# A change to a kernel

A Trainium2 kernel in raw Bass. Each change is traced through the code before it is run; then its result is given, and at the end why.

## The inputs

The reference program's inputs, by name, type and shape:

~~~text
x: float32 [4, 512, 512]
ctx_2048: float32 [4, 512, 512]
itok_BxS_13_99985: int32 [4, 512]
L0_attn_W_qkv: float32 [1536, 512]
L0_attn_W_out: float32 [512, 512]
L0_xattn_gamma: float32 []
L0_ffn_w_gate: float32 [2048, 512]
L0_ffn_w_up: float32 [2048, 512]
L0_ffn_w_down: float32 [512, 2048]
L1_attn_Wq: float32 [512, 512]
L1_attn_bq: float32 [512]
L1_attn_Wk: float32 [512, 512]
L1_attn_bk: float32 [512]
L1_attn_Wv: float32 [512, 512]
L1_attn_bv: float32 [512]
L1_attn_Wo: float32 [512, 512]
L1_attn_bo: float32 [512]
L1_ffn_gate_W_packed: int32 [4096, 256]
L1_ffn_gate_scales: float32 [4096, 16]
L1_ffn_up_W_packed: int32 [4096, 256]
L1_ffn_up_scales: float32 [4096, 16]
L1_ffn_down_W_packed: int32 [512, 2048]
L1_ffn_down_scales: float32 [512, 128]
~~~

## The kernel

This version passes the check below. Parts that the changes do not touch are left out, as marked.

~~~python
from contextlib import ExitStack
import concourse.bass as bass
import numpy as np
from concourse import mybir
F32, F16, BF16 = mybir.dt.float32, mybir.dt.float16, mybir.dt.bfloat16
I32 = mybir.dt.int32
ALU, ACT, AX = mybir.AluOpType, mybir.ActivationFunctionType, mybir.AxisListType
P = 128
NB, S, D = 4, 512, 512
TOK = NB * S
NT = TOK // P
TB = S // P
# ... lines 13 to 19 left out
class Core:
# ... lines 21 to 34 left out
    def sem(self, name):
        self.count += 1
        sem = self.sems.enter_context(self.nc.semaphore(f"{name}_{self.count}"))
# ... lines 38 to 66 left out
def split_from_dram(core, jobs, run=None):
# ... lines 68 to 104 left out
def layernorm(core, transpose=True, even_odd=False, out=None):
# ... lines 106 to 171 left out
class Attention:
    HU = 8
    def __init__(self, units, key_tiles, keys, dv, scale, causal, rows, shift_row):
        self.units, self.key_tiles, self.keys, self.dv, self.scale, self.causal = units, key_tiles, keys, dv, scale, causal
# ... lines 176 to 181 left out
def attention(core, cfg, q_stacks, k_stacks, v_hi, v_lo, v_at, prepare, finish, scratch, mask=None, mask_t=None):
    nc, HU, KT = core.nc, cfg.HU, cfg.n_kt
    U, dv1, keys, NG = cfg.units, cfg.dv + 1, cfg.keys, len(cfg.max_groups)
# ... lines 185 to 204 left out
    part_full, part_free = core.sem("part_full"), core.sem("part_free")
    core.prepared, core.part_full, core.part_free = prepared, part_full, part_free
    core.o, core.scores_done, core.exp_done, core.o_done = o, scores_done, exp_done, o_done
    core.values_used = lambda u: (pv_done, HU * (u + 1) + CREDIT)
    core.heads_scored = lambda u, half: KT * (HU * u + HALF * (half + 1))
    core.exps_before_finish = lambda u: KT * (HU * (u + 1) + (2 if u + 1 < U else 0)) + CREDIT_S
    n_prep = prepare["loads"]
    last_shift = (cfg.shift_row, cfg.shift_row + 2)
    on = lambda u: 0 <= u < U
    preparing = lambda step: step < U and prepare["per_head"]
# ... lines 215 to 218 left out
        earlier = [k for k in same if k < t]
# ... lines 220 to 222 left out
    def before(u, h, n=1):
        return (u - 1, h - n + HU) if isinstance(h, int) and h < n else (u, h - n)
    def extent(qt):
        return (qt + 1) * P if cfg.causal else keys
    with nc.Block() as block:
        @block.tensor
        def _(pe):
# ... lines 230 to 274 left out
            def slot(step, i, j):
                h, half = 2 * i + j, 0 if isinstance(i, int) else 1
                m, c = step - 1, step - 2
                for part in range(2):
                    if on(c):
                        exp_scores(c, h, j, tile_halves[part])
                    if on(m):
# ... lines 282 to 284 left out
                if on(c) and not (c == 0 and isinstance(h, int) and h == 0):
                    values(*before(c, h), 1 - j)
            def begin_half(step, half):
                m, c = step - 1, step - 2
                if on(m):
                    pe.wait_ge(prepared[m % 2][half], 16 * n_prep * (m // 2 + 1))
                if on(c):
                    pe.wait_ge(rows_loaded[c % 2][half], 32 * (c // 2 + 1))
            def end_half(step, half):
                m = step - 1
                if on(m):
                    pe.wait_ge(ring_free, ring_use(m, HALF * (half + 1), half) + 2)
                    nc.tensor.transpose(ring[0][0:HALF * TB, 0:P], top[m % 2][:, half * HALF * TB:(half + 1) * HALF * TB],
                                        core.ident[:]).then_inc(ring_full, 2)
            for step in range(U + 2):
                begin_half(step, 0)
                for j in range(2):
                    slot(step, 0, j)
                if on(step - 3):
                    finish["tensor"](pe, step - 3)
                for j in range(2):
                    slot(step, 1, j)
                end_half(step, 0)
                begin_half(step, 1)
                with pe.Fori(2, HU // 2) as i:
                    for j in range(2):
                        slot(step, i, j)
                end_half(step, 1)
            values(U - 1, HU - 1, 1)
            finish["tensor"](pe, U - 1)
        @block.scalar
        def _(act):
            act.sem_inc(exp_done, CREDIT_S)
            def exps(c, h, j, tiles):
                n = HU * c + h
                act.wait_ge(lo_done, n + 1)
                for t in tiles:
                    kn, w = cfg.key_tiles[t], BANK - cfg.q_from[t]
                    act.wait_ge(scores_done, KT * n + t + 1)
                    nc.scalar.activation(p_exp[j][0:kn, cfg.offset[t]:cfg.offset[t] + w],
                                         s_banks[t % n_s][0:kn, 0:w], ACT.Exp,
                                         scale=cfg.scale).then_inc(exp_done, 1)
            def slot(step, i, j):
                h, half = 2 * i + j, 0 if isinstance(i, int) else 1
                if on(step - 2):
                    exps(step - 2, h, j, tile_halves[0])
                if preparing(step):
                    prepare["scalar"](act, step, i, j, HU * step + h, part_bank)
                if on(step - 2):
                    exps(step - 2, h, j, tile_halves[1])
            for step in range(U + 2):
                if not (on(step - 2) or preparing(step)):
                    continue
                for j in range(2):
                    slot(step, 0, j)
                if on(step - 3):
                    finish["scalar"](act, step - 3)
                for j in range(2):
                    slot(step, 1, j)
                with act.Fori(2, HU // 2) as i:
                    for j in range(2):
                        slot(step, i, j)
            finish["scalar"](act, U - 1)
        @block.vector
        def _(dve):
            dve.sem_inc(ring_free, CREDIT)
            dve.sem_inc(part_free, 1)
            dve.sem_inc(o_done, CREDIT)
            kmax = max(cfg.key_tiles)
            def split_hi(n, j):
                dve.wait_ge(exp_done, KT * (n + 1) + CREDIT_S)
                dve.wait_ge(pv_done, n + 1)
                nc.vector.tensor_copy(p_hi[j][0:kmax, :], p_exp[j][0:kmax, :]).then_inc(hi_done, 1)
            def normalise(u, h, j):
                n = HU * u + h
                acc = o_banks[j][:, 0:TB * dv1].rearrange("p (t e) -> p t e", t=TB)
                r = r_sum[:, TB * j:TB * (j + 1)]
                dve.wait_ge(pv_done, n + 1 + CREDIT)
                nc.vector.reciprocal(r, acc[:, :, cfg.dv]).then_inc(r_done, 1)
                dve.wait_ge(r_done, n + 1)
                per = D // cfg.dv // HU
                dst = o[:].rearrange("p (t d) -> p t d", t=TB)[:, :, ds((u % per) * HU * cfg.dv + h * cfg.dv, cfg.dv)]
                nc.vector.tensor_tensor(dst, acc[:, :, 0:cfg.dv], r.unsqueeze(2).to_broadcast([P, TB, cfg.dv]),
                                        ALU.mult).then_inc(o_done, 1)
            def maxima(u, h, n, groups):
                for g in groups:
                    qts = cfg.max_groups[g]
                    dve.wait_ge(ring_full, n + g + 1)
                    w, k = extent(qts[0]), len(qts)
                    nc.vector.tensor_reduce(top[u % 2][:, ds(h * TB + qts[0], k)],
                                            ring[g % 2][:, 0:k * w].rearrange("p (q k) -> p q k", q=k), AX.X,
                                            ALU.max).then_inc(ring_free, 1)
            def slot(step, i, j):
# ... lines 378 to 394 stand in the diff
                    return
                dve.wait_ge(ring_full, ring_use(m, HALF * (half + 1), half) + 2)
                if m >= 1:
                    dve.wait_ge(rows_loaded[(m - 1) % 2][half], 32 * ((m - 1) // 2 + 1))
                nc.vector.tensor_scalar(neg_hi[half][:], ring[0][0:HALF * TB, 0:P], -1.0, None,
                                        ALU.mult).then_inc(neg_hi_done, 1)
                dve.wait_ge(neg_hi_done, 2 * m + half + 1)
                nc.vector.scalar_tensor_tensor(neg_lo[half][:], ring[0][0:HALF * TB, 0:P], -1.0, neg_hi[half][:],
                                               ALU.mult, ALU.subtract).then_inc(neg_lo_done, 1)
                dve.wait_ge(neg_lo_done, 2 * m + half + 1)
                dve.sem_inc(ring_free, 2)
            for step in range(U + 2):
                for j in range(2):
                    slot(step, 0, j)
                if on(step - 3):
                    finish["vector"](dve, step - 3)
                for j in range(2):
                    slot(step, 1, j)
                end_half(step, 0)
                with dve.Fori(2, HU // 2) as i:
# ... lines 415 to 421 stand in the diff
        @block.gpsimd
        def _(pool):
            pool.sem_inc(lo_done, CREDIT)
            pool.sem_inc(pv_done, CREDIT)
            kmax = max(cfg.key_tiles)
            def slot(step, i, j):
                h = 2 * i + j
                if on(step - 2):
                    pool.wait_ge(hi_done, HU * (step - 2) + h + 1)
                    nc.gpsimd.tensor_tensor(p_lo[j][0:kmax, :], p_exp[j][0:kmax, :], p_hi[j][0:kmax, :],
                                            ALU.subtract).then_inc(lo_done, 1)
                if preparing(step) and "gpsimd" in prepare:
                    prepare["gpsimd"](pool, step, i, j)
            for step in range(U + 2):
                if not (on(step - 2) or (preparing(step) and "gpsimd" in prepare)):
                    continue
                with pool.Fori(0, HU // 2) as i:
                    for j in range(2):
                        slot(step, i, j)
        @block.sync
        def _(sp):
            for step in range(U + 2):
                m = step - 1
                for half in range(2):
                    if on(m):
                        sp.wait_ge(neg_lo_done, 2 * m + half + 1)
                        heads = slice(half * HALF * BANK, (half + 1) * HALF * BANK)
                        for r, part in enumerate((neg_hi, neg_lo)):
                            row = q_stacks[-1][m % 2][cfg.shift_row + r:cfg.shift_row + r + 1, heads]
                            sp.dma_start(row.rearrange("o (k n) -> o k n", k=HALF * TB), part[half][:]
                                         ).then_inc(rows_loaded[m % 2][half], 16)
                    if step < U:
                        prepare["sync"](sp, step, half)
PARTS3 = ((0, 0), (0, 1), (1, 0))
def product(nc, out, lhs, rhs, chunks=DC, more=False):
    for c in range(chunks):
        for n, (a, b) in enumerate(PARTS3):
            last = nc.tensor.matmul(out, lhs(a, c), rhs(b, c), start=(c == 0 and n == 0),
                                    stop=(c == chunks - 1 and n == 2 and not more))
    return last
def output_projection(core, cfg, wo, ot, bias=None):
    nc = core.nc
    flipped, hi_done, lo_done, product_done, added = (
        core.sem(n) for n in ("o_flipped", "ot_hi_done", "ot_lo_done", "out_done", "out_added"))
    per = D // cfg.dv // cfg.HU
    ends = lambda u: (u + 1) % per == 0
    def tensor(pe, u):
        if not ends(u):
            return
# ... lines 471 to 476 stand in the diff
                                           core.ident[:])
            last.then_inc(flipped, 1)
        pe.wait_ge(lo_done, DC * (b + 1))
        for t in range(TB):
            product(nc, core.psum[t][:], lambda a, c: ot[a][:, c * S + t * P:c * S + (t + 1) * P],
                    lambda a, c: wo[a][:, c * D:(c + 1) * D]).then_inc(product_done, 1)
        pe.wait_ge(added, TB * (b + 1))
    def scalar(act, u):
        if not ends(u):
            return
        b = u // per
        if b:
            act.wait_ge(product_done, TB * b)
        for c in range(DC):
            act.wait_ge(flipped, DC * b + c + 1)
            nc.scalar.copy(ot[0][:, c * S:(c + 1) * S], core.psum[c][:]).then_inc(hi_done, 1)
    def vector(dve, u):
        if not ends(u):
            return
        b = u // per
        for c in range(DC):
            dve.wait_ge(hi_done, DC * b + c + 1)
            nc.vector.tensor_tensor(ot[1][:, c * S:(c + 1) * S], core.psum[c][:], ot[0][:, c * S:(c + 1) * S],
                                    ALU.subtract).then_inc(lo_done, 1)
        if bias is not None:
            for t in range(TB):
                xt = core.x[:, (b * TB + t) * D:(b * TB + t + 1) * D]
                nc.vector.tensor_tensor(xt, xt, bias[:], ALU.add).then_inc(core.bias_added, 1)
            dve.wait_ge(core.bias_added, TB * (b + 1))
        for t in range(TB):
            xt = core.x[:, (b * TB + t) * D:(b * TB + t + 1) * D]
            dve.wait_ge(product_done, TB * b + t + 1)
            nc.vector.tensor_tensor(xt, core.psum[t][:], xt, ALU.add).then_inc(added, 1)
        dve.wait_ge(added, TB * (b + 1))
    return dict(tensor=tensor, scalar=scalar, vector=vector)
def stack_loads(core, cfg, q_stack, k_stack, scratch_hi, scratch_lo, runs):
    def load(sp, u, half, sem):
        heads = slice(half * cfg.HU // 2, (half + 1) * cfg.HU // 2)
        view = lambda part, k: part[u, (2 * half + k) * P:(2 * half + k + 1) * P, :].rearrange("(h r) n -> r h n", r=32)
        stack = lambda tile, n: tile[u % 2][32 * n:32 * n + 32, :].rearrange("r (h n) -> r h n", h=cfg.HU)[:, heads, :]
        for n, (qp, kp) in enumerate(((scratch_hi, scratch_hi), (scratch_lo, scratch_hi), (scratch_hi, scratch_lo))):
            sp.dma_start(stack(q_stack, n), view(qp, 0)).then_inc(sem, 16)
            for col, tok, count in runs:
                sp.dma_start(stack(k_stack, n)[:, :, col:col + count], view(kp, 1)[:, :, tok:tok + count]).then_inc(sem, 16)
    return load
def parts_to_stacks(core, part, scratch, stored, load, sp, u, half):
    for n, dram in enumerate(scratch):
        sp.dma_start(dram[u, 2 * half * P:2 * (half + 1) * P, :].rearrange("(m p) n -> p m n", p=P),
                     part[n][:, 2 * half * S:2 * (half + 1) * S].rearrange("p (m n) -> p m n", m=2)).then_inc(stored, 16)
    sp.wait_ge(stored, 64 * u + 32 * (half + 1))
    if u >= 2:
        sp.wait_ge(core.scores_done, core.heads_scored(u - 2, half))
    load(sp, u, half, core.prepared[u % 2][half])
def causal_attention(core, wqkv_t, wout_t, mask_dram, scratch_hi, scratch_lo):
    nc = core.nc
    DH, H, WC = 32, 16, 3 * D
    with ExitStack() as scope:
        sb = lambda name, cols, dt, rows=P: core.sbuf(scope, name, cols, dt, rows)
        w = [sb("wqkv", DC * WC, F16) for _ in range(2)]
        wo = [sb("wout", DC * D, F16) for _ in range(2)]
        split_from_dram(core, [(wqkv_t, w[0], w[1]), (wout_t, wo[0], wo[1])])
        cfg = Attention(2 * NB, [P] * TB, S, DH, DH ** -0.5, True, (96,), 96)
        HU = cfg.HU
        VT = HU * (DH + 1)
        VU = TB * VT
        q_stack = [sb("q_stack", HU * S, F16) for _ in range(2)]
        k_stack = [sb("k_stack", HU * S, F16) for _ in range(2)]
        v_hi, v_lo = sb("v_hi", 3 * VU, F16), sb("v_lo", 3 * VU, F16)
        part = [sb("qk_part", 4 * S, F16) for _ in range(2)]
        ot = [sb("ot", DC * S, F16) for _ in range(2)]
        masks = [sb("mask", P, F16) for _ in range(2)]
        set_, mask_loaded = core.sem("ones_set"), core.sem("mask_loaded")
        with nc.Block() as block:
            @block.vector
            def _(dve):
                for tile, value in ((v_hi, 1.0), (v_lo, 0.0)):
                    nc.vector.memset(tile[:], value).then_inc(set_, 1)
                for b in range(2):
                    nc.vector.memset(k_stack[b][96:98, :], 1.0).then_inc(set_, 1)
                dve.wait_ge(set_, 4)
# ... lines 557 to 566 left out
        def tensor(pe, u, i, j, n, bank):
            b, g = divmod(u, 2)
            pe.wait_ge(core.part_free, n + 1)
# ... lines 570 to 589 left out
        def vector(dve, u, i, j, n, bank):
            whole, hi, lo = operands(u, i, j, bank)
            dve.wait_ge(part_done, n + 1)
            nc.vector.tensor_tensor(lo, whole, hi, ALU.subtract).then_inc(core.part_free, 1)
        def sync(sp, u, half):
            sp.wait_ge(core.part_free, HU * u + (half + 1) * HU // 2 + 1)
# ... lines 596 to 600 left out
def split_tiles(core, name, pieces, width, shape=None, store=None):
# ... lines 602 to 648 left out
    DH, HU = 64, 8
# ... lines 650 to 683 left out
        cfg = Attention(NB, [P] * TB, S, DH, DH ** -0.5, False, (P, DH + 1), DH + 1)
# ... lines 685 to 774 left out
def bitnet_ffn(core, gate_t, up_t, down_t):
# ... lines 776 to 778 left out
    with ExitStack() as scope:
# ... lines 780 to 803 left out
        with nc.Block() as block:
# ... lines 805 to 895 left out
            def _(dve):
                def chain(done, first, steps):
                    for k, make in enumerate(steps):
                        make().then_inc(done, 1)
                        dve.wait_ge(done, first + k + 1)
# ... lines 901 to 958 left out
def rope_attention(core, a, scratch_hi, scratch_lo):
    nc = core.nc
    DH, H, HU, NQK = 32, 16, 8, 4 * D
# ... lines 962 to 965 left out
    cfg = Attention(2 * NB, [KN, KN], KEYS, DH, DH ** -0.5, False, (96,), 96)
    VT = H * (DH + 1)
    with ExitStack() as scope:
# ... lines 969 to 1047 left out
        core.bias_added = core.sem("bias_added")
        stored = core.sem("part_stored")
        load = stack_loads(core, cfg, q_stack, k_stack, scratch_hi, scratch_lo, runs)
        def tensor(pe, u, i, order, n, bank):
            b, g = divmod(u, 2)
            pe.wait_ge(core.part_free, n + 1)
# ... lines 1054 to 1056 left out
        def vector(dve, u, i, order, n, bank):
            tile = i + 4 * u
            dve.wait_ge(core.part_full, n + 1)
            nc.vector.scalar_tensor_tensor(turned[order][:], bank[:], bias_qk[:, ds(i * 2 + u % 2 * 8 + order, 1)],
                                           rope[order][:], ALU.add, ALU.mult).then_inc(core.part_free, 1)
            if order == 0:
                return
            dve.wait_ge(core.part_free, n + 2)
# ... lines 1065 to 1082 left out
def expert_ffn(core, ctx_t, tokens):
# ... lines 1084 to 1086 left out
    with ExitStack() as scope:
# ... lines 1088 to 1117 left out
        def steps(engine, first, second):
            def body(b, last):
                for e in range(E):
                    if e + 1 < E:
                        first(b, e + 1)
                    elif not last:
                        first(b + 1, 0)
                    second(b, e)
            first(0, 0)
# ... lines 1127 to 1195 left out
def nvfp4_ffn(core, a):
# ... lines 1197 to 1199 left out
    NG, NN = N // GROUP, GROUP // P
# ... lines 1201 to 1435 left out
def program(nc, a, out, first=0, last=6):
    with ExitStack() as ctx:
        core = Core(nc, ctx)
# ... lines 1439 to 1444 left out
        def go(n, f, *args, **norm):
            if first <= n < last:
# ... lines 1447 to 1454 left out
~~~

## The check

Each version is built for the chip and then run in the instruction-level simulator with its race detector on. The run must end, and the outputs must be finite and agree with the reference within bounds. A version can fail by a data race, a semaphore race, a deadlock, NaN or inf, wrong values, a read of memory that it has not written, or a refusal by the build. The simulator fills memory that was never written with NaN and refuses most reads of bytes that still belong to an earlier tile.

## Change 1, to the kernel above

~~~diff
--- before.py
+++ after.py
@@ -378,17 +378,16 @@
                 h, half = 2 * i + j, 0 if isinstance(i, int) else 1
                 m, c = step - 1, step - 2
                 first = c == 0 and isinstance(h, int)
-                if on(c) and not (first and h == 0):
-                    u1, h1 = before(c, h)
-                    split_hi(HU * u1 + h1, 1 - j)
+                if on(c) and not (first and h < 2):
+                    normalise(*before(c, h, 2), j)
                 if on(m):
                     maxima(m, h, ring_use(m, h, half), group_halves[0])
                 if preparing(step):
                     prepare["vector"](dve, step, i, j, HU * step + h, part_bank)
                 if on(m):
                     maxima(m, h, ring_use(m, h, half), group_halves[1])
-                if on(c) and not (first and h < 2):
-                    normalise(*before(c, h, 2), j)
+                if on(c):
+                    split_hi(HU * c + h, j)
             def end_half(step, half):
                 m = step - 1
                 if not on(m):
@@ -415,7 +414,6 @@
                     for j in range(2):
                         slot(step, i, j)
                 end_half(step, 1)
-            split_hi(HU * U - 1, 1)
             normalise(U - 1, HU - 2, 0)
             normalise(U - 1, HU - 1, 1)
             finish["vector"](dve, U - 1)
@@ -471,6 +469,7 @@
         b, o = u // per, core.o
         pe.wait_ge(core.exp_done, core.exps_before_finish(u))
         pe.wait_ge(core.o_done, cfg.HU * (u + 1) + 2)
+        pe.wait_ge(core.part_free, 1 + cfg.HU * min(u + 3, cfg.units) + (2 if u + 3 < cfg.units else 0))
         for c in range(DC):
             for t in range(TB):
                 last = nc.tensor.transpose(core.psum[c][:, t * P:(t + 1) * P], o[:, t * D + c * P:t * D + (c + 1) * P],
~~~

### Trace

1. Hunks in order.
 - Vector `slot`: `normalise(*before(c, h, 2), j)` moves from the end to the front. `split_hi` moves from the front to the end and now takes the current head `HU * c + h` with buffer `j`. Touched: `p_hi`, `p_exp`, `o_banks`, `r_sum`, `o`, `hi_done`, `r_done`, `o_done`.
 - Vector tail: `split_hi(HU * U - 1, 1)` is removed.
 - `output_projection.tensor`: one more wait, on `core.part_free`, before the transposes into `core.psum[0..3]`.

2. Is every head split exactly once? Formerly slot h split h-1, and the tail split the last. Now slots (c,0) to (c,7) split 8c to 8c+7. The first trip splits head 0 into buffer 0; step U+1 ends with 8U-1 in buffer 1. `hi_done` still counts n+1 in head order, which the pool's `hi_done >= n + 1` expects. The removed tail carried only its own two waits, now made inside the slot.

3. Are the buffers free? `split_hi(n)` waits `pv_done >= n+1`. The pool credits `pv_done`, and `normalise` waits `n + 1 + CREDIT` for head n. With the two alternating buffers a credit of 2 means head n-2's values are finished. The exponentials wait is also intact, so the data orders remain.

4. Can the late split stall the loop? At slot h, vector waits for exponentials h, which need PE scores of slot h and the scalar prepare of slot h. PE in slot h ends with `values` for h-1, needing the low part of h-1, split in vector slot h-1. Ring releases for slot h come from `maxima` ahead of `split_hi`. The early `normalise` of h-2 needs values issued in PE slot h-1. The pool gets `hi_done` for h in vector slot h, no later in vector's queue than before. No cycle appears in these lines.

5. What did moving `normalise` remove for the finish? Before, `o_done` of unit u's last head came after vector's prepare and maxima in slot (u+3, 1). Now it precedes them. The new wait restores the prepare part: initial 1, plus 8 per finished unit, plus 2 for slots 0 and 1 of step u+3. For causal, U = 8 and `ends` picks u = 1: 1 + 8*4 + 2 = 35, reached by vector's prepare in slots 0 and 1, ahead of `finish["vector"]`. For u = 7: 1 + 8*8 = 65, the whole supply. Rope's `vector` also increments `part_free` once per slot, so its numbers match too.

6. Do the second-half maxima still read a bank the transposes overwrite? That depends on which banks are `ring`; the allocation is left out. The finish guarded exponentials and now the part bank, which fits score and part banks in 0 to 3, but this remains unproved.

7. Does every user supply `part_free`? `preparing = lambda step: step < U and prepare["per_head"]` admits a configuration without per-head preparation. Causal and rope both show per-slot `vector` callbacks that increment `part_free`. The remaining one is `Attention(NB, [P] * TB, S, DH, ...)` with DH = 64 and U = 4, beside `split_tiles` with its `store` argument. Its prepare dictionary and finish are left out. The flag has a purpose only if some caller gives false, and this is the only printed candidate.

8. Numbers for that case: vector's `dve.sem_inc(part_free, 1)` gives 1, and with `preparing` false no slot calls `prepare["vector"]`. If its finish is `output_projection`, `per` = 512 // 64 // 8 = 1, so u = 0 already ends. The new wait asks for 1 + 8*min(3,4) + 2 = 27. The semaphore stays at 1. PE stops there; scalar then waits on `flipped`, and vector on `hi_done` inside its finish.

9. Does that attention use `output_projection`? The call is not printed. Causal and rope both have `per` = 2; the general `per` and `ends` are needed only by a caller with another dv, and 64 is the only other one. `finish["tensor"]` is also called unconditionally by `attention`. The evidence is strong but indirect.

10. Weighing: the reordering itself closes by steps 2 to 5. The ring bank question is open but secondary. The new wait counts per-head preparations in a routine that appears to be shared with an attention making none; there it can never be met, on every schedule. The forecast is a hang at that first output projection, with doubt resting on the left-out caller.

Verdict before the run: it deadlocks (chance of passing: 29 in 100).

### Result

The version passed the check.

## Why change 1 passed

A near version failed with a data race:

~~~text
PsumBankConflict: PSUM bank conflict (core 0): PE WRITE(bank3) and the earlier DVE READ(bank3) both use PSUM bank 3, partitions 0-31, and nothing orders them: the earlier instruction is DVE instruction #215 and engine PE is only synchronized with DVE instructions through #214.
Prior Instruction I-7979 : DVE TensorTensor wait:S[part_done_44]>=34 out=[dt.float16@v_lo_35_set+1056:[[3168, 128], [33, 8], [1, 32]]] in=[dt.float32@bank3_set:[[512, 128], [1, 256]], dt.float16@v_hi_34_set+1056:[[3168, 128], [33, 8], [1, 32]]] op=AluOpType.subtract  update:S[part_free_85]++1
[cut]
~~~

From that version to this one:

~~~diff
--- before.py
+++ after.py
@@ -470,4 +470,5 @@
         pe.wait_ge(core.exp_done, core.exps_before_finish(u))
         pe.wait_ge(core.o_done, cfg.HU * (u + 1) + 2)
+        pe.wait_ge(core.part_free, 1 + cfg.HU * min(u + 3, cfg.units) + (2 if u + 3 < cfg.units else 0))
         for c in range(DC):
             for t in range(TB):
~~~

The riskiest place is the last normalise of a finished unit. At step 4 (u = 1), vector slot h = 1 normalises head 7 of unit 1. That brings `o_done` to 16 plus the credit, the 18 that `pe.wait_ge(core.o_done, cfg.HU * (u + 1) + 2)` asks for.

Before the change, this normalise stood after `prepare["vector"]`, so meeting that wait also proved that the part bank had been read. The change puts it first, so the wait no longer covers that read. The `exp_done` wait counts scalar's exponentials, and the message shows that it does not reach this read.

The added wait closes this: 1 + 8·min(4, 8) + 2 = 35. Slot h = 1 of step 4 has n = 33, and its subtraction raises `part_free` to exactly 35.

The near version lacks only that line. Its message names a DVE read of bank 3 with `part_done_44]>=34`, which is n + 1, and the update `part_free_85`. PE knows DVE only through #214, the instruction before that read; in the printed slot `normalise` and then the first-half `maxima` stand ahead of it. The bank 3 write is likely the transpose into `core.psum[c]` with c = 3.

The rule comes from the message: two engines using one bank need an order. The Trainium skill's PSUM page says the same per bank and quadrant. For u = 5 and 7 the target is 65, the full supply of 64 slots plus the initial 1. The simulator pass does not settle the chip.

The trace in hindsight. Step 7 only named a candidate for `per_head` false, which the run neither confirms nor refutes; steps 8 to 10 built a hang on it and went wrong. Step 8's figures (1 held, 27 asked) hold only if the DH = 64 attention both sets `per_head` false and uses `output_projection`. No printed line says either, and the passing run shows the two do not hold together.

Step 9's support was weak in itself: `per = D // cfg.dv // cfg.HU` and `ends` already do real work at dv = 32, where `per` is 2 and odd units finish. They are no sign of another caller. Calling `finish["tensor"]` unconditionally does not say which finish it is. What the printed code does show, step 5 had already counted: causal and rope callbacks raise `part_free` and meet 35 and 65. The forecast should have rested there.

Step 5 found the order lost by the move but named it as a count, without following it to the bank. Step 6 left the second-half `maxima` open; the run reported no conflict there, though the ring's banks are not printed. Steps 2 to 4 stand.

To carry over. When an instruction whose semaphore is waited on moves ahead of other reads on its queue, list what that wait used to cover and check that some wait still reaches the last of those reads whose bank or buffer the waiting engine then overwrites. Do not forecast a hang from a caller whose arguments are not printed.
